# A change to a kernel

A Trainium2 kernel in raw Bass. Each change is traced through the code before it is run; then its result is given, and at the end why.

## The inputs

From the reference program:

~~~python
kernel_name = 'mk_adaln_ffn_d1_seqx_r8_2e0ff6'
~~~

The reference program's inputs, by name, type and shape:

~~~text
x: float32 [128, 32, 512]
itok_B_3_7: int32 [128]
L0_cond_A: float32 [8, 512, 16]
L0_cond_B: float32 [8, 16, 512]
L0_ffn_gate_w: int32 [1376, 512]
L0_ffn_gate_s: float32 [1376, 1]
L0_ffn_up_w: int32 [1376, 512]
L0_ffn_up_s: float32 [1376, 1]
L0_ffn_down_w: int32 [512, 1376]
L0_ffn_down_s: float32 [512, 1]
~~~

## The kernel

This version passes the check below. Parts that the changes do not touch are left out, as marked.

~~~python
from contextlib import ExitStack
import numpy as np
import concourse.bass as bass
from concourse import mybir
F32 = mybir.dt.float32
F32R = mybir.dt.float32r
BF16 = mybir.dt.bfloat16
I32 = mybir.dt.int32
ALU = mybir.AluOpType
ACT = mybir.ActivationFunctionType
AX = mybir.AxisListType
P = 128
NB, TOK, D = 128, 32, 512
NA, R = 8, 16
# ... lines 15 to 26 stand in the diff
IOTA, BNUM, IDENT, ADAPTER, WHI, WLO, SELHI, SELLO = 0, 1, 2, 3, 4, 5, 6, 7
NCONST = SELLO + 1
NSEL = NCONST - WHI
def blocks_of(width):
    return [(o, min(P, width - o)) for o in range(0, width, P)]
def constants():
# ... lines 33 to 36 left out
    src = np.arange(P)
    half, slot, rank = src // (SLOTS * R), src // R % SLOTS, src % R
    dst = np.arange(P)
# ... lines 40 to 43 left out
    put(SELHI, same & (slot[:, None] == 0) & (term // 2 == 0))
    put(SELLO, same & (slot[:, None] == 0) & (term // 2 == 1))
    put(IOTA, np.arange(P)[None, :])
    put(BNUM, np.arange(P)[:, None])
    put(ADAPTER, (src // R)[:, None])
    return k.astype(mybir.dt.np(BF16))
def reached(engine, sem, count):
    if not isinstance(count, int) or count > 0:
        engine.wait_ge(sem, count)
def over_groups(engine, group):
    for k in range(UNROLL):
# ... lines 55 to 65 stand in the diff
            return ctx.enter_context(nc.sbuf_tensor(name, shape, dt))
        def sem(name):
            return ctx.enter_context(nc.semaphore(name))
        kb = sb("consts_bf", [P, NCONST * P], BF16)
        kf = sb("consts_f32", [P, WHI * P], F32)
# ... lines 71 to 74 left out
        ident = kf[:, IDENT * P:(IDENT + 1) * P]
        adapter_of_row = kf[:, ADAPTER * P:ADAPTER * P + 1]
        def selector(n):
            return kr[:, (n - WHI) * P:(n - WHI + 1) * P]
        ids_col = sb("ids_col", [P, 1], I32)
        ids_row = sb("ids_row", [P, NB], I32)
        slot_col = sb("slot_col", [P, 1], I32)
        slot_row = sb("slot_row", [P, NB], I32)
        key_col = sb("key_col", [P, 1], F32)
        key_row = sb("key_row", [P, NB], F32)
        before = sb("before", [P, NB], F32)
        place = sb("place", [P, 1], F32)
        ids_f = sb("ids_f", [P, 1], F32)
        permute = sb("permute", [P, NB], F32)
        ids_wide = sb("ids_wide", [P, P], F32)
        order = sb("order", [1, NB], I32)
# ... lines 91 to 97 stand in the diff
        a_hi = sb("a_hi", [P, DC, P], F32R)
# ... lines 99 to 134 stand in the diff
        sort_consts_in = sem("sort_consts_in")
        consts_in, ids_in, a_in, b_in = sem("consts_in"), sem("ids_in"), sem("a_in"), sem("b_in")
        scales_in, down_scale_in = [sem(f"scales_in{n}") for n in range(2 * NC)], sem("down_scale_in")
        NW = 2 * NC + DC
        w_in = [sem(f"w_in{n}") for n in range(NW)]
        sort_step, consts_ready = sem("sort_step"), sem("consts_ready")
        permute_ready, sorted_ready, order_ready = sem("permute_ready"), sem("sorted_ready"), sem("order_ready")
        bt_ready, bt_copied = sem("bt_ready"), sem("bt_copied")
        a_split = sem("a_split")
        wt_ready, wt_copied = sem("wt_ready"), [sem("wt_copied_dve"), sem("wt_copied_act")]
# ... lines 145 to 164 stand in the diff
            return F, [(0, P)]
        def w_parts(n):
            width, tiles = w_block(n)
            full = sum(size == P for _, size in tiles)
            parts = [(P, 0, full * width)]
            if full < len(tiles):
                parts.append((tiles[-1][1], full * width, width))
            return parts
        ROUNDS = range(-1, 2 * NC)
        IN_ROUND = {n: [n + 1] for n in range(-1, 2 * NC - 1)} | {2 * NC - 1: []}
        for n in range(DC):
            IN_ROUND[2 * NC - 3 + min(n, 2)].append(2 * NC + n)
        WT_RING = len(wt_ps)
        WT = []
        WT_ROUND, WT_END = {}, {}
        for n in ROUNDS:
            start = len(WT)
            for b in IN_ROUND[n]:
                WT += [(b, q) for q in range(DC if b < 2 * NC else NC)]
                WT_END[b] = len(WT)
# ... lines 185 to 190 stand in the diff
        def copied_by(engine_no, count):
            return sum(dealt(m) == engine_no for m in range(count))
        def sel_copied_by(engine_no, count):
            return sum(e == engine_no for e in SEL_DEAL[:count])
        block = ctx.enter_context(nc.Block())
        @block.sync
        def _(sp):
            sp.dma_start(ids_row[:, :], ids.rearrange("(o b) -> o b", o=1).to_broadcast([P, NB])).then_inc(ids_in, 16)
            sp.dma_start(ids_col[:, :], ids.rearrange("(b o) -> b o", o=1)).then_inc(ids_in, 16)
            sp.dma_start(kb[:, 0:WHI * P], consts[:, 0:WHI * P]).then_inc(sort_consts_in, 16)
            sp.dma_start(a_f[:, :, :], lora_a.rearrange("i (p c) r -> p i (c r)", c=DC)).then_inc(a_in, 16)
# ... lines 202 to 244 stand in the diff
                for s in range(1, SLOTS):
                    for half in range(HALVES):
                        src = (half * SLOTS + s) * R
                        for term in range(TERMS):
                            dst = (half * TERMS + term) * R
                            part = ag_hi if term // 2 == 0 else ag_lo
                            sp.dma_start(ag_all[dst:dst + R, s * AGW:(s + 1) * AGW].bitcast(F32),
                                         part[src:src + R, :].bitcast(F32)).then_inc(slots_in, 16)
            def group(base, steps, k):
                first = isinstance(base, int) and base + k == 0
                if not first:
                    store_y(base, k, 1)
                if not (isinstance(base, int) and base + k + UNROLL - 1 >= NG):
# ... lines 258 to 267 stand in the diff
                if n >= NBF:
                    pool.wait_ge(wt_ready, WT_END[n - NBF])
                if n < 2 * NC:
                    src = gate_w if n % 2 == 0 else up_w
                    f0 = CHUNKS[n // 2][0]
                    for rows, c0, cols in w_parts(n):
                        r0, tiles = f0 + c0 // D * P, cols // D
                        pool.dma_start(w_bf[0:rows, n % NBF, c0:c0 + cols].rearrange("p (t d) -> p t d", t=tiles),
                                       src[r0:r0 + rows * tiles, :].rearrange("(t p) d -> p t d", t=tiles)).then_inc(w_in[n], 16)
                else:
                    r0 = (n - 2 * NC) * P
                    pool.dma_start(w_bf[:, n % NBF, 0:F], down_w[r0:r0 + P, :]).then_inc(w_in[n], 16)
            def part_slots(base, k, ahead):
                g, par = base + (k + ahead), (k + ahead) % 2
                mask = slot_mask[:, :, bass.ds(g * PER, PER)].unsqueeze(3).to_broadcast([P, SLOTS, PER, TOK])
                pool.wait_ge(w_copied, g + 1)
                nc.gpsimd.tensor_tensor(w_slot[:, par, :, :].rearrange("p s (j t) -> p s j t", j=PER),
# ... lines 285 to 293 stand in the diff
                if not (isinstance(base, int) and base + k + 1 == NG):
                    part_slots(base, k, 1)
                if not (isinstance(base, int) and base + k == 0):
                    add_residual(base, k, 1)
            over_groups(pool, group)
        def wt_copy(engine_no, engine, copy, m):
            n, q = WT[m]
            engine.wait_ge(wt_ready, m + 1)
            src = wt_ps[m % WT_RING]
            if n < 2 * NC:
                width = CHUNKS[n // 2][1]
                if n >= 2:
                    engine.wait_ge(ag_ready, n - 1)
                copy(gt[:, n % 2, q, 0:width], src[:, 0:width]).then_inc(wt_copied[engine_no], 1)
            else:
                c = n - 2 * NC
                tiles = blocks_of(CHUNKS[q][1])
                full = sum(size == P for _, size in tiles)
                k0 = CHUNKS[q][0] // P
                last = copy(down_t[:, k0:k0 + full, c * P:(c + 1) * P],
                            src[:, 0:full * P].rearrange("p (t d) -> p t d", t=full))
                if full < len(tiles):
                    size = tiles[-1][1]
                    last = copy(down_t[0:size, k0 + full, c * P:(c + 1) * P], src[0:size, full * P:(full + 1) * P])
                last.then_inc(wt_copied[engine_no], 1)
        def sel_copy(engine_no, engine, copy, n):
            engine.wait_ge(sel_ready, n + 1)
            width = CHUNKS[n // 2][1]
            copy(ag_all[:, ag_columns(n)], sel_ps[n % 2][:, 0:width]).then_inc(sel_copied[engine_no], 1)
# ... lines 323 to 325 left out
        def prepare(engine_no, engine, copy, ag_stage, ag_low, front):
            for n in ROUNDS:
# ... lines 328 to 337 left out
                if n >= 1:
                    if SEL_DEAL[n - 1] == engine_no:
                        sel_copy(engine_no, engine, copy, n - 1)
                ag_low(n)
        @block.scalar
        def _(act):
            def copy(dst, src):
                return nc.scalar.activation(dst, src, ACT.Copy)
            act.wait_ge(sort_consts_in, 16)
            nc.scalar.activation(silu[:, 0, 0:1], kb[:, IDENT * P:IDENT * P + 1], ACT.Silu).then_inc(table_in, 1)
            act.wait_ge(table_in, 1)
            def ag_stage(n):
                if 0 <= n < 2 * NC:
# ... lines 351 to 397 stand in the diff
            def then(instruction):
                steps[0] += 1
                instruction.then_inc(sort_step, 1)
                dve.wait_ge(sort_step, steps[0])
            nc.vector.memset(warm[:, :], 0.0).then_inc(warm_ready, 1)
            dve.wait_ge(ids_in, 32)
            then(nc.vector.tensor_scalar(slot_row[:, :], ids_row[:, :], SLOTS - 1, None, ALU.bitwise_and))
            then(nc.vector.tensor_scalar(slot_col[:, :], ids_col[:, :], SLOTS - 1, None, ALU.bitwise_and))
            dve.wait_ge(sort_consts_in, 16)
            then(nc.vector.tensor_copy(kf[:, :], kb[:, 0:WHI * P]))
            then(nc.vector.scalar_tensor_tensor(key_row[:, :], slot_row[:, :], float(NB), iota, ALU.mult, ALU.add))
# ... lines 409 to 413 left out
            nc.vector.tensor_scalar(permute[:, :], iota, place[:, 0:1], None, ALU.is_equal).then_inc(permute_ready, 1)
# ... lines 415 to 417 left out
            then(nc.vector.tensor_copy(hi, a_by_chunk))
            nc.vector.tensor_tensor(lo, a_by_chunk, hi, ALU.subtract).then_inc(a_split, 1)
            def take_order():
                dve.wait_ge(sorted_ready, 1)
                nc.vector.tensor_copy(order[:, :], sort_ps[0:1, 0:NB])
                nc.vector.tensor_copy(sorted_ids[:, :], sort_ps[:, NB:2 * NB]).then_inc(order_ready, 1)
                dve.wait_ge(consts_in, 16)
                nc.vector.tensor_copy(kr[:, :], kb[:, WHI * P:NCONST * P]).then_inc(consts_ready, 1)
            def routes_and_masks():
                nc.vector.tensor_scalar(adapter_mask[:, :], sorted_ids[:, :], adapter_of_row, None, ALU.is_equal)
                then(nc.vector.tensor_scalar(slots_wide[:, :], sorted_ids[:, :], SLOTS - 1, None, ALU.bitwise_and))
# ... lines 429 to 439 stand in the diff
                    dve.wait_ge(scales_in[n], 16)
# ... lines 441 to 447 stand in the diff
                    return
                par, width = n % 2, CHUNKS[n // 2][1]
                dve.wait_ge(ag_hi_ready, n + 1)
                nc.vector.tensor_tensor(ag_lo[:, ag_columns(n)], ag[:, par, 0:width], ag_hi[:, ag_columns(n)],
                                        ALU.subtract).then_inc(ag_lo_ready, 1)
            def split_u(base, k, ahead):
                g = base + (k + ahead)
                mask = adapter_mask[:, bass.ds(g * PER, PER)].unsqueeze(2).to_broadcast([P, PER, TOK])
                src = u_ps.rearrange("p (j t) -> p j t", j=PER)
                dve.wait_ge(u_ready, g + 1)
                reached(dve, u_split, g)
                nc.vector.tensor_tensor(um[:, :].rearrange("p (j t) -> p j t", j=PER), src, mask, ALU.mult).then_inc(um_ready, 1)
                reached(dve, w_ready, g)
                dve.wait_ge(um_ready, g + 1)
                nc.vector.tensor_copy(u_hi[:, :], um[:, :]).then_inc(u_hi_ready, 1)
                dve.wait_ge(u_hi_ready, g + 1)
                nc.vector.tensor_tensor(u_lo[:, :], um[:, :], u_hi[:, :], ALU.subtract).then_inc(u_split, 1)
            def front(n):
                if n == FRONT - 1:
                    dve.wait_ge(order_ready, 1)
                    routes_and_masks()
                elif n == FRONT + 1:
                    split_u(0, 0, 0)
# ... lines 471 to 509 stand in the diff
                pe.wait_ge(permute_ready, 1)
                nc.tensor.matmul(sort_ps[:, 0:NB], batch_no, permute[:, :], start=True, stop=True)
                nc.tensor.matmul(sort_ps[:, NB:2 * NB], ids_wide[:, :], permute[:, :], start=True, stop=True)\
                  .then_inc(sorted_ready, 1)
            def wt_transposes(m):
                n, q = WT[m]
                if q == 0:
                    pe.wait_ge(w_in[n], 16 * len(w_parts(n)))
# ... lines 518 to 520 left out
                dst = wt_ps[m % WT_RING]
                if n < 2 * NC:
                    for t, (o, size) in enumerate(blocks_of(CHUNKS[n // 2][1])):
                        rows = w_bf[0:size, n % NBF, t * D:(t + 1) * D].rearrange("f (p c) -> f c p", c=DC)
                        last = nc.tensor.transpose(dst[:, o:o + size], rows[:, q, :], ident_bf[0:size, 0:size])
                else:
                    for t, (o, size) in enumerate(blocks_of(CHUNKS[q][1])):
                        at = CHUNKS[q][0] + o
                        last = nc.tensor.transpose(dst[0:size, t * P:(t + 1) * P], w_bf[:, n % NBF, at:at + size],
                                                   ident_bf)
                last.then_inc(wt_ready, 1)
            def ag_products(n):
                if n == 0:
                    pe.wait_ge(a_split, 1)
                width = CHUNKS[n // 2][1]
# ... lines 536 to 538 left out
                for q in range(DC):
                    for part in (a_lo, a_hi):
                        last = nc.tensor.matmul(ag_ps[:, 0:width], part[:, q, :], gt[:, n % 2, q, 0:width],
                                                start=(q == 0 and part is a_lo), stop=(q == DC - 1 and part is a_hi))
                last.then_inc(ag_ready, 1)
            def spread(n):
                width = CHUNKS[n // 2][1]
                if n == 0:
                    pe.wait_ge(consts_ready, 1)
                pe.wait_ge(ag_lo_ready, n + 1)
                if n == 0:
                    pe.wait_ge(order_ready, 1)
                if n >= 2:
                    pe.wait_ge(sel_copied[SEL_DEAL[n - 2]], sel_copied_by(SEL_DEAL[n - 2], n - 1))
# ... lines 553 to 575 stand in the diff
            def front(n):
                if n == FRONT - 1:
                    pe.wait_ge(b_in, 16)
                    for c in range(DC):
                        last = nc.tensor.transpose(bank[6][:, c * P:(c + 1) * P], b_nat[:, c * P:(c + 1) * P], ident)
# ... lines 581 to 591 stand in the diff
                nc.tensor.matmul(ag_ps[:, :], warm[:, 0:P], warm[:, :], start=True, stop=True)
            pe.wait_ge(sort_consts_in, 16)
            for n in ROUNDS:
# ... lines 595 to 597 left out
                if n == -1:
                    sort_products()
                if 0 <= n < 2 * NC:
# ... lines 601 to 687 stand in the diff
    from concourse.bass_utils import run_bass_kernel_spmd
    arrays = {"x_in_dram": x, "ids_dram": itok_B_3_7, "lora_a_dram": L0_cond_A, "lora_b_dram": L0_cond_B,
              "gate_w_dram": L0_ffn_gate_w, "gate_s_dram": L0_ffn_gate_s, "up_w_dram": L0_ffn_up_w,
# ... lines 691 to 694 left out
    aps = [nc.dram_tensor(name, a.shape, mybir.dt.from_np(a.dtype), kind="ExternalInput").ap() for name, a in arrays.items()]
    out = nc.dram_tensor("out_dram", (NB, TOK, D), F32, kind="ExternalOutput").ap()
# ... lines 697 to 699 left out
~~~

## The check

Each version is built for the chip and then run in the instruction-level simulator with its race detector on. The run must end, and the outputs must be finite and agree with the reference within bounds. A version can fail by a data race, a semaphore race, a deadlock, NaN or inf, wrong values, a read of memory that it has not written, or a refusal by the build. The simulator fills memory that was never written with NaN and refuses most reads of bytes that still belong to an earlier tile.

## Change 1, to the kernel above

~~~diff
--- before.py
+++ after.py
@@ -15,12 +15,18 @@
 F = 1376
 HALVES, SLOTS = 2, 4
 TERMS = 4
-PER = P // TOK
+PER = 8
 NG = NB // PER
+GT = PER * TOK
+TILES = GT // P
+TB = P // TOK
 DC = D // P
 CW = 512
 CHUNKS = [(c, min(CW, F - c)) for c in range(0, F, CW)]
 NC = len(CHUNKS)
+BLOCKS = [(f, min(P, F - f)) for f in range(0, F, P)]
+SB = CW // GT
+NS = -(-len(BLOCKS) // SB)
 AGW = 2 * F
 WARMUP = 10
 UNROLL = 4
@@ -55,11 +61,11 @@
         group(0, 0, k)
     with engine.Fori(1, NG // UNROLL - 1) as turn:
         base = engine.snap(turn * UNROLL)
-        steps = engine.snap(turn * (UNROLL * NC))
+        steps = engine.snap(turn * (UNROLL * NS))
         for k in range(UNROLL):
             group(base, steps, k)
     for k in range(UNROLL):
-        group(NG - UNROLL, (NG - UNROLL) * NC, k)
+        group(NG - UNROLL, (NG - UNROLL) * NS, k)
 def program(nc, x, ids, lora_a, lora_b, gate_w, gate_s, up_w, up_s, down_w, down_s, consts, out):
     with ExitStack() as ctx:
         def sb(name, shape, dt):
@@ -91,7 +97,6 @@
         sorted_ids = sb("sorted_ids", [P, NB], I32)
         routes = sb("routes", [1, NG, 2], I32)
         slots_wide = sb("slots_wide", [P, NB], I32)
-        slots_past = sb("slots_past", [P, NB], F32)
         slot_mask = sb("slot_mask", [P, SLOTS, NB], F32)
         adapter_mask = sb("adapter_mask", [P, NB], F32)
         a_f = sb("a_f", [P, NA, DC * R], F32)
@@ -99,36 +104,39 @@
         a_lo = sb("a_lo", [P, DC, P], F32R)
         b_nat = sb("b_nat", [P, D], F32)
         bt = sb("bt", [P, DC, P], F32)
-        scales = sb("scales", [P, AGW], F32)
         down_scale = sb("down_scale", [P, D], F32)
-        NBF = 6
+        NBF = 5
         w_bf = sb("w_bf", [P, NBF, 4 * D], BF16)
         gt = sb("gt", [P, 2, DC, CW], F32R)
-        ag = sb("ag", [P, 2, CW], F32)
         ag_hi = sb("ag_hi", [P, AGW], F32R)
         ag_lo = sb("ag_lo", [P, AGW], F32R)
         ag_all = sb("ag_all", [P, SLOTS * AGW], F32R)
         down_t = sb("down_t", [P, len(blocks_of(F)), D], F32R)
-        x_in = sb("x_in", [P, UNROLL, D], F32)
-        xt = sb("xt", [P, D], F32)
-        um = sb("um", [P, P], F32)
-        u_hi = sb("u_hi", [P, P], F32R)
-        u_lo = sb("u_lo", [P, P], F32R)
-        w = sb("w", [P, 2, P], F32R)
-        w_slot = sb("w_slot", [P, 2, SLOTS, P], F32R)
+        ag_cur = [ag_hi, ag_lo]
+        x_in = sb("x_in", [P, UNROLL * TILES, D], F32)
+        xt = sb("xt", [P, DC, GT], F32)
+        um = sb("um", [P, GT], F32)
+        u_hi = sb("u_hi", [P, GT], F32R)
+        u_lo = sb("u_lo", [P, GT], F32R)
+        w = sb("w", [P, 2, GT], F32R)
+        w_slot = sb("w_slot", [P, 2, SLOTS, GT], F32R)
         silu = sb("silu", [P, 2, CW], F32)
         h = sb("h", [P, 2, CW], F32)
         h_hi = sb("h_hi", [P, 2, CW], F32R)
         h_lo = sb("h_lo", [P, 2, CW], F32R)
-        y = sb("y", [P, 2, D], F32)
+        Y_RING = 2 * TILES
+        y = sb("y", [P, Y_RING, D], F32)
+        ag = h
+        scales = y
         bank = [ctx.enter_context(nc.psum_tensor(f"bank{n}", [P, CW], F32)) for n in range(8)]
         gate_ps, up_ps = [bank[0], bank[2]], [bank[1], bank[3]]
-        ht_ps, y_ps = bank[4], [bank[5], bank[7]]
-        xt_ps, u_ps, w_ps = bank[6], bank[6][:, 0:P], bank[6][:, P:2 * P]
+        y_ps = [bank[4], bank[5]]
+        xt_ps, u_ps, w_ps = [bank[6], bank[7]], bank[6][:, 0:GT], bank[7][:, 0:GT]
         wt_ps = [bank[m][:, 0:CW // 2].bitcast(BF16) for m in (0, 1, 2, 4)]
         ag_ps = bank[3]
         sel_ps = [bank[5], bank[7]]
         sort_ps = bank[7]
+        first_w_ps = bank[6][:, GT:2 * GT]
         warm = sb("warm", [P, CW], BF16)
         warm_ready = sem("warm_ready")
         table_in = sem("table_in")
@@ -145,20 +153,29 @@
         ag_ready, ag_scaled, ag_hi_ready, ag_lo_ready = sem("ag_ready"), sem("ag_scaled"), sem("ag_hi_ready"), sem("ag_lo_ready")
         sel_ready, sel_copied = sem("sel_ready"), [sem("sel_copied_dve"), sem("sel_copied_act")]
         slots_in = sem("slots_in")
-        x_loaded = [sem(f"x_loaded{k}") for k in range(UNROLL)]
+        x_loaded = [sem(f"x_loaded{k}") for k in range(UNROLL * TILES)]
+        ag_in = [sem("ag_in0"), sem("ag_in1")]
         xt_ready, xt_copied = sem("xt_ready"), sem("xt_copied")
         u_ready, um_ready, u_hi_ready, u_split = sem("u_ready"), sem("um_ready"), sem("u_hi_ready"), sem("u_split")
         w_ready, w_copied = sem("w_ready"), sem("w_copied")
         parts_ready = sem("parts_ready")
         gu_ready, silu_ready, h_ready = sem("gu_ready"), sem("silu_ready"), sem("h_ready")
-        ht_ready, hi_ready, lo_ready = sem("ht_ready"), sem("hi_ready"), sem("lo_ready")
+        hi_ready, lo_ready = sem("hi_ready"), sem("lo_ready")
         down_done, y_scaled, res_ready = sem("down_done"), sem("y_scaled"), sem("res_ready")
         last_res_ready = sem("last_res_ready")
-        y_stored = [sem("y_stored0"), sem("y_stored1")]
+        y_stored = [sem(f"y_stored{n}") for n in range(Y_RING)]
         SLOT_DMAS = (SLOTS - 1) * HALVES * TERMS
         def ag_columns(n):
             f0, width = CHUNKS[n // 2]
             return slice(n % 2 * F + f0, n % 2 * F + f0 + width)
+        def step_blocks(c):
+            return [(b, c * SB + b, BLOCKS[c * SB + b][1]) for b in range(min(SB, len(BLOCKS) - c * SB))]
+        def used(buffer, par, c):
+            blocks = step_blocks(c)
+            return buffer[0:blocks[0][2], par, 0:len(blocks) * GT]
+        def used_ps(ps, c):
+            blocks = step_blocks(c)
+            return ps[0:blocks[0][2], 0:len(blocks) * GT]
         def w_block(n):
             if n < 2 * NC:
                 return D, blocks_of(CHUNKS[n // 2][1])
@@ -185,6 +202,7 @@
             WT_ROUND[n] = range(start, min(start + WT_RING, len(WT))), range(min(start + WT_RING, len(WT)), len(WT))
         DEAL = (1, 1, 1, 1) + (0, 1, 1, 0, 1, 1, 0, 1) * 4
         SEL_DEAL = (0, 1, 0, 1, 1, 0)
+        U_STEP, W_STEP = 3, 4
         FRONT = 3
         def dealt(m):
             return DEAL[m]
@@ -202,43 +220,54 @@
             sp.dma_start(kb[:, WHI * P:NCONST * P], consts[:, WHI * P:NCONST * P]).then_inc(consts_in, 16)
             def load_scales(n):
                 (f0, width), src = CHUNKS[n // 2], gate_s if n % 2 == 0 else up_s
-                sp.dma_start(scales[:, ag_columns(n)], src[f0:f0 + width, :].rearrange("f o -> o f").to_broadcast([P, width]))\
+                if n >= Y_RING:
+                    sp.wait_ge(ag_scaled, n - Y_RING + 1)
+                sp.dma_start(scales[:, n % Y_RING, 0:width], src[f0:f0 + width, :].rearrange("f o -> o f").to_broadcast([P, width]))\
                   .then_inc(scales_in[n], 16)
             load_scales(0)
             rows_in = x.rearrange("b n d -> (b n) d")
             rows_out = out.rearrange("b n d -> (b n) d")
-            held = {use: [sp.alloc_register(f"{use}{j}") for j in range(PER)] for use in ("loaded_batch", "stored_batch")}
-            def batches_of(g, use):
-                sp.load(held[use], order[0:1, bass.ds(g * PER, PER)])
+            held = {use: [sp.alloc_register(f"{use}{j}") for j in range(TB)] for use in ("loaded_batch", "stored_batch")}
+            copied_slot = sp.alloc_register("copied_slot")
+            def batches_of(tile, use):
+                sp.load(held[use], order[0:1, bass.ds(tile * TB, TB)])
                 return [sp.snap(r, min_val=0, max_val=NB - 1) for r in held[use]]
             def load_x(base, k, ahead):
-                slot = (k + ahead) % UNROLL
-                batches = batches_of(base + (k + ahead), "loaded_batch")
-                if not (isinstance(base, int) and base + k + ahead < UNROLL):
-                    sp.wait_ge(res_ready, base + (k + ahead + 1 - UNROLL))
-                for j, b in enumerate(batches):
-                    sp.dma_start(x_in[j * TOK:(j + 1) * TOK, slot, :], rows_in[bass.ds(b * TOK, TOK), :]).then_inc(x_loaded[slot], 16)
+                for t in range(TILES):
+                    slot = (k + ahead) % UNROLL * TILES + t
+                    tile = (base + (k + ahead)) * TILES + t
+                    batches = batches_of(tile, "loaded_batch")
+                    if not isinstance(tile, int) or tile >= UNROLL * TILES:
+                        sp.wait_ge(res_ready, tile - (UNROLL * TILES - 1))
+                    for j, b in enumerate(batches):
+                        sp.dma_start(x_in[j * TOK:(j + 1) * TOK, slot, :], rows_in[bass.ds(b * TOK, TOK), :]).then_inc(x_loaded[slot], 16)
             def store_y(base, k, back, last=False):
-                g = base + (k - back)
-                half = (k - back) % 2
-                batches = batches_of(g, "stored_batch")
-                if last:
-                    sp.wait_ge(last_res_ready, 1)
-                else:
-                    sp.wait_ge(res_ready, g + 1)
-                for j, b in enumerate(batches):
-                    sp.dma_start(rows_out[bass.ds(b * TOK, TOK), :], y[j * TOK:(j + 1) * TOK, half, :]).then_inc(y_stored[half], 16)
-            sp.wait_ge(w_in[0], 16 * len(w_parts(0)))
-            load_scales(1)
-            sp.dma_start(b_nat[:, :], lora_b.rearrange("i r d -> (i r) d")).then_inc(b_in, 16)
-            load_scales(2)
+                for t in range(TILES):
+                    tile = (base + (k - back)) * TILES + t
+                    slot = (k - back) % 2 * TILES + t
+                    batches = batches_of(tile, "stored_batch")
+                    if last:
+                        sp.wait_ge(last_res_ready, t + 1)
+                    else:
+                        sp.wait_ge(res_ready, tile + 1)
+                    for j, b in enumerate(batches):
+                        sp.dma_start(rows_out[bass.ds(b * TOK, TOK), :], y[j * TOK:(j + 1) * TOK, slot, :]).then_inc(y_stored[slot], 16)
             sp.wait_ge(order_ready, 1)
             for k in range(UNROLL - 1):
                 load_x(0, 0, k)
-                if k == 0:
-                    for n in range(3, 2 * NC):
-                        load_scales(n)
+                if k < 2:
+                    load_scales(k + 3)
+            load_scales(2 * NC - 1)
             sp.dma_start(down_scale[:, :], down_s.rearrange("d o -> o d").to_broadcast([P, D])).then_inc(down_scale_in, 16)
+            def copy_slot(base, steps, k):
+                g, par = base + (k + 1), (k + 1) % 2
+                sp.load([copied_slot], routes[0:1, bass.ds(g, 1), 0:1])
+                slot = sp.snap(copied_slot, min_val=0, max_val=SLOTS - 1)
+                sp.wait_ge(gu_ready, steps + k * NS)
+                if isinstance(g, int) and g == 2:
+                    sp.wait_ge(slots_in, 16 * SLOT_DMAS)
+                    sp.wait_ge(sel_ready, 2 * NC)
+                sp.dma_start(ag_cur[par][:, :].bitcast(F32), ag_all[:, bass.ds(slot * AGW, AGW)].bitcast(F32)).then_inc(ag_in[par], 16)
             def fill_slots():
                 sp.wait_ge(ag_hi_ready, 2 * NC)
                 sp.wait_ge(ag_lo_ready, 2 * NC)
@@ -258,10 +287,12 @@
                     load_x(base, k, UNROLL - 1)
                 if first:
                     fill_slots()
+                elif not (isinstance(base, int) and base + k + 1 >= NG):
+                    copy_slot(base, steps, k)
             over_groups(sp, group)
             store_y(NG - UNROLL, UNROLL - 1, 0, last=True)
-            for half in range(2):
-                sp.wait_ge(y_stored[half], 16 * PER * NG // 2)
+            for slot in range(Y_RING):
+                sp.wait_ge(y_stored[slot], 16 * TB * NG // 2)
         @block.gpsimd
         def _(pool):
             for n in range(NW):
@@ -285,9 +316,10 @@
                                         w[:, par, :].rearrange("p (j t) -> p j t", j=PER).unsqueeze(1)
                                         .to_broadcast([P, SLOTS, PER, TOK]), mask, ALU.mult).then_inc(parts_ready, 1)
             def add_residual(base, k, back):
-                half, slot = (k - back) % 2, (k - back) % UNROLL
-                pool.wait_ge(y_scaled, base + (k - back + 1))
-                nc.gpsimd.tensor_tensor(y[:, half, :], y[:, half, :], x_in[:, slot, :], ALU.add).then_inc(res_ready, 1)
+                for t in range(TILES):
+                    slot, x_slot = (k - back) % 2 * TILES + t, (k - back) % UNROLL * TILES + t
+                    pool.wait_ge(y_scaled, (base + (k - back)) * TILES + (t + 1))
+                    nc.gpsimd.tensor_tensor(y[:, slot, :], y[:, slot, :], x_in[:, x_slot, :], ALU.add).then_inc(res_ready, 1)
             pool.wait_ge(order_ready, 2)
             part_slots(0, 0, 0)
             def group(base, steps, k):
@@ -351,47 +383,51 @@
                     width = CHUNKS[n // 2][1]
                     act.wait_ge(ag_scaled, n + 1)
                     copy(ag_hi[:, ag_columns(n)], ag[:, n % 2, 0:width]).then_inc(ag_hi_ready, 1)
-            def copy_xt(g):
-                act.wait_ge(xt_ready, g + 1)
+            def copy_xt(base, k, ahead, t, ps):
+                g = base + (k + ahead)
+                act.wait_ge(xt_ready, g * TILES + (t + 1))
                 reached(act, u_ready, g)
-                copy(xt[:, :], xt_ps[:, :]).then_inc(xt_copied, 1)
-            def copy_w(g, par):
+                copy(xt[:, :, t * P:(t + 1) * P], ps[:, :].rearrange("p (c m) -> p c m", c=DC)).then_inc(xt_copied, 1)
+            def copy_w(base, steps, k, ahead, ps):
+                g, par = base + (k + ahead), (k + ahead) % 2
                 act.wait_ge(w_ready, g + 1)
-                reached(act, gu_ready, NC * (g - 1))
+                if steps is not None:
+                    reached(act, gu_ready, steps + k * NS)
                 reached(act, parts_ready, g - 1)
-                copy(w[:, par, :], w_ps).then_inc(w_copied, 1)
+                copy(w[:, par, :], ps).then_inc(w_copied, 1)
             def front(n):
                 if n == FRONT - 1:
                     act.wait_ge(bt_ready, 1)
                     copy(bt[:, :, :].rearrange("p c m -> p (c m)"), bank[6][:, :]).then_inc(bt_copied, 1)
                 elif n == FRONT:
-                    copy_xt(0)
+                    copy_xt(0, 0, 0, 0, bank[6])
+                elif n == FRONT + 1:
+                    copy_xt(0, 0, 0, 1, bank[6])
                 elif n == FRONT + 2:
-                    copy_w(0, 0)
+                    copy_w(0, None, 0, 0, first_w_ps)
             prepare(1, act, copy, ag_stage, lambda n: None, front)
-            def split_hi(s, par):
-                act.wait_ge(ht_ready, s + 1)
-                reached(act, down_done, s - 1)
-                copy(h_hi[:, par, :], ht_ps[:, :]).then_inc(hi_ready, 1)
+            def split_hi(s, par, c):
+                act.wait_ge(h_ready, s + 1)
+                reached(act, down_done, (s - 1) * TILES)
+                copy(used(h_hi, par, c), used(h, par, c)).then_inc(hi_ready, 1)
             def group(base, steps, k):
                 g = base + k
                 final = isinstance(base, int) and g + 1 == NG
-                for c in range(NC):
-                    s, par = steps + (k * NC + c), (NC * k + c) % 2
+                for c in range(NS):
+                    s, par = steps + (k * NS + c), (NS * k + c) % 2
                     if isinstance(s, int) and s == 0:
                         last_sel_copy(1, act, copy)
-                    if c == 0 and not final:
-                        copy_xt(g + 1)
-                    if c == 2 and not final:
-                        copy_w(g + 1, (k + 1) % 2)
-                    width = CHUNKS[c][1]
+                    if c - 1 in range(TILES) and not final:
+                        copy_xt(base, k, 1, c - 1, xt_ps[c - 1])
+                    if c == W_STEP + 1 and not final:
+                        copy_w(base, steps, k, 1, w_ps)
                     act.wait_ge(gu_ready, s + 1)
                     reached(act, h_ready, s - 1)
-                    nc.scalar.activation(silu[:, par, 0:width], gate_ps[par][:, 0:width], ACT.Silu).then_inc(silu_ready, 1)
+                    nc.scalar.activation(used(silu, par, c), used_ps(gate_ps[par], c), ACT.Silu).then_inc(silu_ready, 1)
                     if not (isinstance(s, int) and s == 0):
-                        split_hi(s - 1, 1 - par)
+                        split_hi(s - 1, 1 - par, (c - 1) % NS)
             over_groups(act, group)
-            split_hi(NG * NC - 1, (NG * NC - 1) % 2)
+            split_hi(NG * NS - 1, (NG * NS - 1) % 2, NS - 1)
         @block.vector
         def _(dve):
             steps = [0]
@@ -429,11 +465,8 @@
                 by_group = slots_wide[0:1, :].rearrange("o (g j) -> o g j", j=PER)
                 nc.vector.tensor_copy(routes[:, :, 0], by_group[:, :, 0])
                 nc.vector.tensor_tensor(routes[:, :, 1], by_group[:, :, PER - 1], by_group[:, :, 0], ALU.subtract)
-                wide = slots_wide[:, :].rearrange("p (g j) -> p g j", j=PER)
-                then(nc.vector.tensor_tensor(slots_past[:, :].rearrange("p (g j) -> p g j", j=PER), wide,
-                                             wide[:, :, 0:1].to_broadcast([P, NG, PER]), ALU.subtract))
                 for n in range(SLOTS):
-                    last = nc.vector.tensor_scalar(slot_mask[:, n, :], slots_past[:, :], float(n), None, ALU.is_equal)
+                    last = nc.vector.tensor_scalar(slot_mask[:, n, :], slots_wide[:, :], float(n), None, ALU.is_equal)
                 last.then_inc(order_ready, 1)
             def ag_stage(n):
                 if 0 <= n < 2 * NC:
@@ -441,7 +474,7 @@
                     width = CHUNKS[n // 2][1]
                     dve.wait_ge(ag_ready, n + 1)
                     reached(dve, ag_lo_ready, n - 1)
-                    nc.vector.tensor_tensor(ag[:, n % 2, 0:width], ag_ps[:, 0:width], scales[:, ag_columns(n)],
+                    nc.vector.tensor_tensor(ag[:, n % 2, 0:width], ag_ps[:, 0:width], scales[:, n % Y_RING, 0:width],
                                             ALU.mult).then_inc(ag_scaled, 1)
             def ag_low(n):
                 if not 0 <= n < 2 * NC:
@@ -471,39 +504,39 @@
             take_order()
             prepare(0, dve, nc.vector.tensor_copy, ag_stage, ag_low, front)
             dve.wait_ge(down_scale_in, 16)
-            def split_lo(s, par):
+            def split_lo(s, par, c):
                 dve.wait_ge(hi_ready, s + 1)
-                nc.vector.tensor_tensor(h_lo[:, par, :], ht_ps[:, :], h_hi[:, par, :], ALU.subtract).then_inc(lo_ready, 1)
+                nc.vector.tensor_tensor(used(h_lo, par, c), used(h, par, c), used(h_hi, par, c), ALU.subtract).then_inc(lo_ready, 1)
             def scale_y(base, k, back):
-                g, half = base + (k - back), (k - back) % 2
-                dve.wait_ge(down_done, NC * (g + 1))
-                if not isinstance(g, int) or g >= 2:
-                    dve.wait_ge(y_stored[half], 8 * PER * (base + (k - back - half)))
-                nc.vector.tensor_tensor(y[:, half, :], y_ps[half][:, :], down_scale[:, :], ALU.mult).then_inc(y_scaled, 1)
+                for t in range(TILES):
+                    tile, slot = (base + (k - back)) * TILES + t, (k - back) % 2 * TILES + t
+                    dve.wait_ge(down_done, (base + (k - back)) * (NS * TILES) + ((NS - 1) * TILES + t + 1))
+                    if not isinstance(tile, int) or tile >= Y_RING:
+                        dve.wait_ge(y_stored[slot], 16 * TB // Y_RING * (tile - slot))
+                    nc.vector.tensor_tensor(y[:, slot, :], y_ps[t][:, :], down_scale[:, :], ALU.mult).then_inc(y_scaled, 1)
             def group(base, steps, k):
                 g = base + k
                 final = isinstance(base, int) and g + 1 == NG
-                for c in range(NC):
-                    s, par = steps + (k * NC + c), (NC * k + c) % 2
+                for c in range(NS):
+                    s, par = steps + (k * NS + c), (NS * k + c) % 2
                     if isinstance(s, int) and s == 0:
                         last_sel_copy(0, dve, nc.vector.tensor_copy)
-                    if c == 1 and not final:
+                    if c == U_STEP + 1 and not final:
                         split_u(base, k, 1)
                     if c == 2 and not (isinstance(g, int) and g == 0):
                         scale_y(base, k, 1)
-                    width = CHUNKS[c][1]
                     dve.wait_ge(silu_ready, s + 1)
-                    reached(dve, ht_ready, s - 1)
-                    nc.vector.tensor_tensor(h[:, par, 0:width], silu[:, par, 0:width], up_ps[par][:, 0:width],
-                                            ALU.mult).then_inc(h_ready, 1)
+                    reached(dve, lo_ready, s - 1)
+                    nc.vector.tensor_tensor(used(h, par, c), used(silu, par, c), used_ps(up_ps[par], c), ALU.mult).then_inc(h_ready, 1)
                     if not (isinstance(s, int) and s == 0):
-                        split_lo(s - 1, 1 - par)
+                        split_lo(s - 1, 1 - par, (c - 1) % NS)
             over_groups(dve, group)
-            split_lo(NG * NC - 1, (NG * NC - 1) % 2)
+            split_lo(NG * NS - 1, (NG * NS - 1) % 2, NS - 1)
             scale_y(NG - UNROLL, UNROLL - 1, 0)
-            half, slot = (NG - 1) % 2, (NG - 1) % UNROLL
-            dve.wait_ge(y_scaled, NG)
-            nc.vector.tensor_tensor(y[:, half, :], y[:, half, :], x_in[:, slot, :], ALU.add).then_inc(last_res_ready, 1)
+            for t in range(TILES):
+                slot, x_slot = (NG - 1) % 2 * TILES + t, (NG - 1) % UNROLL * TILES + t
+                dve.wait_ge(y_scaled, (NG - 1) * TILES + t + 1)
+                nc.vector.tensor_tensor(y[:, slot, :], y[:, slot, :], x_in[:, x_slot, :], ALU.add).then_inc(last_res_ready, 1)
         @block.tensor
         def _(pe):
             def sort_products():
@@ -553,23 +586,21 @@
                 dst = sel_ps[n % 2][:, 0:width]
                 nc.tensor.matmul(dst, selector(SELHI), ag_hi[:, ag_columns(n)], start=True, stop=False)
                 nc.tensor.matmul(dst, selector(SELLO), ag_lo[:, ag_columns(n)], start=False, stop=True).then_inc(sel_ready, 1)
-            def transpose_x(base, k, ahead):
-                g, slot = base + (k + ahead), (k + ahead) % UNROLL
-                pe.wait_ge(x_loaded[slot], 16 * (base + (k + ahead - slot)) + 16 * PER)
+            def transpose_x(base, k, ahead, t, ps):
+                slot = (k + ahead) % UNROLL * TILES + t
+                pe.wait_ge(x_loaded[slot], 16 * TB // UNROLL * (base + (k + ahead) - (k + ahead) % UNROLL) + 16 * TB)
                 for c in range(DC):
-                    last = nc.tensor.transpose(xt_ps[:, c * P:(c + 1) * P], x_in[:, slot, c * P:(c + 1) * P], ident)
+                    last = nc.tensor.transpose(ps[:, c * P:(c + 1) * P], x_in[:, slot, c * P:(c + 1) * P], ident)
                 last.then_inc(xt_ready, 1)
             def down_ranks(g):
-                pe.wait_ge(xt_copied, g + 1)
+                pe.wait_ge(xt_copied, g * TILES + TILES)
                 for c in range(DC):
-                    last = nc.tensor.matmul(u_ps, bt[:, c, :], xt[:, c * P:(c + 1) * P], start=(c == 0), stop=(c == DC - 1))
+                    last = nc.tensor.matmul(u_ps, bt[:, c, :], xt[:, c, :], start=(c == 0), stop=(c == DC - 1))
                 last.then_inc(u_ready, 1)
-            def spread_u(g):
-                if isinstance(g, int) and g == 0:
-                    pe.wait_ge(consts_ready, 1)
+            def spread_u(g, ps):
                 pe.wait_ge(u_split, g + 1)
-                nc.tensor.matmul(w_ps, selector(WHI), u_hi[:, :], start=True, stop=False)
-                nc.tensor.matmul(w_ps, selector(WLO), u_lo[:, :], start=False, stop=True).then_inc(w_ready, 1)
+                nc.tensor.matmul(ps, selector(WHI), u_hi[:, :], start=True, stop=False)
+                nc.tensor.matmul(ps, selector(WLO), u_lo[:, :], start=False, stop=True).then_inc(w_ready, 1)
             routes_held = [[pe.alloc_register(f"route{par}{n}") for n in range(2)] for par in range(2)]
             def load_route(g, par):
                 pe.load(routes_held[par], routes[0:1, bass.ds(g, 1), :])
@@ -581,11 +612,11 @@
                     last.then_inc(bt_ready, 1)
                 elif n == FRONT:
                     pe.wait_ge(bt_copied, 1)
-                    transpose_x(0, 0, 0)
+                    transpose_x(0, 0, 0, 0, bank[6])
                 elif n == FRONT + 1:
                     down_ranks(0)
                 elif n == FRONT + 2:
-                    spread_u(0)
+                    spread_u(0, first_w_ps)
                     load_route(0, 0)
             pe.wait_ge(warm_ready, 1)
             for _ in range(WARMUP):
@@ -601,87 +632,103 @@
                     ag_products(n)
                 for m in WT_ROUND[n][1]:
                     wt_transposes(m)
+                if n == FRONT:
+                    pe.wait_ge(xt_copied, 1)
+                    transpose_x(0, 0, 0, 1, bank[6])
                 if n >= 1:
                     spread(n - 1)
             def spread_in_place(c):
                 for e in range(2):
-                    pe.wait_ge(sel_copied[e], sel_copied_by(e, 2 * (c + 1)))
+                    pe.wait_ge(sel_copied[e], sel_copied_by(e, 2 * (c * SB * P // CW + 1)))
                     pe.wait_ge(wt_copied[e], copied_by(e, len(WT) - 2 if c == 0 else len(WT)))
-            def gate_up(base, s, k, c, route):
-                g, par = base + k, (NC * k + c) % 2
-                f0, width = CHUNKS[c]
+                if c == 1:
+                    for e in range(2):
+                        pe.wait_ge(sel_copied[e], sel_copied_by(e, 2 * NC))
+            def gate_up(base, steps, k, c, route):
+                g, s, par = base + k, steps + (k * NS + c), (NS * k + c) % 2
                 first_slot, meets = route
-                def products(lhs, slot, start, stop):
-                    for kind, dst in ((0, gate_ps[par]), (1, up_ps[par])):
-                        at = slot * AGW + (kind * F + f0)
-                        last = nc.tensor.matmul(dst[:, 0:width], lhs, ag_all[:, bass.ds(at, width)], start=start, stop=stop)
+                def products(ag, at, rhs, start, stop):
+                    for b, n, size in step_blocks(c):
+                        f0 = BLOCKS[n][0]
+                        for kind, dst in ((0, gate_ps[par]), (1, up_ps[par])):
+                            col = at + kind * F + f0
+                            last = nc.tensor.matmul(dst[0:size, b * GT:(b + 1) * GT], ag[:, col:col + size], rhs,
+                                                    start=start, stop=stop)
                     if stop:
                         last.then_inc(gu_ready, 1)
-                with pe.If(meets == 0):
+                def passes(slots):
+                    reached(pe, h_ready, s - 1)
+                    if c == 0:
+                        pe.wait_ge(parts_ready, g + 1)
+                    for n in slots:
+                        products(ag_all, n * AGW, w_slot[:, k % 2, n, :], n == slots[0], n == slots[-1])
+                def one_slot(ag):
+                    reached(pe, h_ready, s - 1)
                     if c == 0:
                         pe.wait_ge(w_copied, g + 1)
-                    products(w[:, k % 2, :], first_slot, True, True)
+                        if ag is not ag_all:
+                            pe.wait_ge(ag_in[k % 2], 8 * (base + (k - k % 2)))
+                    products(ag, 0, w[:, k % 2, :], True, True)
+                if isinstance(g, int) and g < 2:
+                    with pe.If(first_slot + meets == 0):
+                        one_slot(ag_all)
+                    with pe.Else():
+                        if s == 0:
+                            pe.wait_ge(slots_in, 16 * SLOT_DMAS)
+                        passes(range(SLOTS))
+                    return
+                with pe.If(meets == 0):
+                    one_slot(ag_cur[k % 2])
                 with pe.Else():
+                    with pe.If(meets == 1):
+                        with pe.If(first_slot == 0):
+                            passes((0, 1))
+                        with pe.Else():
+                            with pe.If(first_slot == 1):
+                                passes((1, 2))
+                            with pe.Else():
+                                passes((2, 3))
+                    with pe.Else():
+                        passes(range(SLOTS))
+            def down(g, s, par, c):
+                pe.wait_ge(lo_ready, s + 1)
+                blocks = step_blocks(c)
+                for t in range(TILES):
                     if c == 0:
-                        pe.wait_ge(parts_ready, g + 1)
-                    with pe.If(meets == 1):
-                        for n in range(2):
-                            products(w_slot[:, k % 2, n, :], (first_slot + n) % SLOTS, n == 0, n == 1)
-                    with pe.Else():
-                        for n in range(SLOTS):
-                            products(w_slot[:, k % 2, n, :], (first_slot + n) % SLOTS, n == 0, n == SLOTS - 1)
-            def transpose_h(s, par, c):
-                pe.wait_ge(h_ready, s + 1)
-                reached(pe, lo_ready, s)
-                for o, size in blocks_of(CHUNKS[c][1]):
-                    last = nc.tensor.transpose(ht_ps[0:size, o:o + P], h[:, par, o:o + size], ident)
-                last.then_inc(ht_ready, 1)
-            def down(g, half, s, par, c):
-                if c == 0:
-                    reached(pe, y_scaled, g - 1)
-                tiles = blocks_of(CHUNKS[c][1])
-                for o, size in tiles:
-                    n = (CHUNKS[c][0] + o) // P
-                    for part in (h_lo, h_hi):
-                        last = nc.tensor.matmul(y_ps[half][:, :], part[0:size, par, o:o + P], down_t[0:size, n, :],
-                                                start=(n == 0 and part is h_lo),
-                                                stop=(c == NC - 1 and o == tiles[-1][0] and part is h_hi))
-                last.then_inc(down_done, 1)
+                        reached(pe, y_scaled, (g - 1) * TILES + (t + 1))
+                    for b, n, size in blocks:
+                        for part in (h_lo, h_hi):
+                            last = nc.tensor.matmul(y_ps[t][:, :], part[0:size, par, b * GT + t * P:b * GT + (t + 1) * P],
+                                                    down_t[0:size, n, :], start=(n == 0 and part is h_lo),
+                                                    stop=(n == len(BLOCKS) - 1 and part is h_hi))
+                    last.then_inc(down_done, 1)
             def group(base, steps, k):
                 g = base + k
                 final = isinstance(base, int) and g + 1 == NG
                 first = isinstance(base, int) and g == 0
                 route = [pe.snap(r, min_val=0, max_val=SLOTS - 1) for r in routes_held[k % 2]]
-                if isinstance(base, int) and g < UNROLL - 1:
-                    with pe.If(route[0] + route[1] > 0):
-                        pe.wait_ge(slots_in, 16 * SLOT_DMAS)
-                elif isinstance(base, int) and g == UNROLL - 1:
-                    pe.wait_ge(slots_in, 16 * SLOT_DMAS)
-                for c in range(NC):
-                    s, par = steps + (k * NC + c), (NC * k + c) % 2
-                    if c == 1 and not final:
-                        down_ranks(g + 1)
-                    if c == 2 and not final:
-                        spread_u(g + 1)
+                for c in range(NS):
+                    s, par = steps + (k * NS + c), (NS * k + c) % 2
                     if first:
                         spread_in_place(c)
-                    gate_up(base, s, k, c, route)
-                    if c == 0 and not final:
-                        transpose_x(base, k, 1)
+                    gate_up(base, steps, k, c, route)
+                    if not final:
+                        if c in range(TILES):
+                            transpose_x(base, k, 1, c, xt_ps[c])
+                        if c == 1:
+                            load_route(g + 1, (k + 1) % 2)
+                        if c == U_STEP:
+                            down_ranks(g + 1)
+                        if c == W_STEP + 0:
+                            spread_u(g + 1, w_ps)
                     if first and c == 0:
                         spread(2 * NC - 1)
-                    if c == 1 and not final:
-                        load_route(g + 1, (k + 1) % 2)
-                    if not (first and c == 0):
-                        transpose_h(s - 1, 1 - par, (c - 1) % NC)
                     if not (first and c < 2):
-                        down(g if c == 2 else g - 1, (k + (c == 2) + 1) % 2, s - 2, par, (c - 2) % NC)
+                        down(g if c >= 2 else g - 1, s - 2, par, (c - 2) % NS)
             over_groups(pe, group)
-            S = NG * NC
-            transpose_h(S - 1, (S - 1) % 2, NC - 1)
-            down(NG - 1, (NG - 1) % 2, S - 2, S % 2, NC - 2)
-            pe.wait_ge(lo_ready, S)
-            down(NG - 1, (NG - 1) % 2, S - 1, (S - 1) % 2, NC - 1)
+            S = NG * NS
+            down(NG - 1, S - 2, S % 2, NS - 2)
+            down(NG - 1, S - 1, (S - 1) % 2, NS - 1)
 def kernel(x, itok_B_3_7, L0_cond_A, L0_cond_B, L0_ffn_gate_w, L0_ffn_gate_s, L0_ffn_up_w, L0_ffn_up_s,
            L0_ffn_down_w, L0_ffn_down_s):
     import concourse.bacc as bacc
~~~

### Trace

1. Hunks in order.
- Constants: PER 4 to 8, so NG=16, GT=256, TILES=2, TB=4; BLOCKS has 11 entries (last width 96), SB=2, NS=6.
- `over_groups`: steps are counted in NS.
- Buffers: `slots_past` and the wide `scales` go, NBF becomes 5, `ag = h`, `scales = y`, `ag_cur = [ag_hi, ag_lo]`; `x_in`, `xt`, `w`, `w_slot`, `y` grow.
- Banks: `y_ps` on 4 and 5, `xt_ps` on 6 and 7, `u_ps` in 6, `w_ps` in 7, `first_w_ps` in 6.
- Semaphores: `ag_in` is added, `ht_ready` goes, `x_loaded` becomes 8 and `y_stored` 4.
- SP: `load_scales` uses a ring of 4, loads and stores go per tile, four lines before `order_ready` are deleted, `copy_slot` is added.
- Pool: residual per tile. ACT: `copy_xt`, `copy_w`, `split_hi`.
- DVE: masks use absolute slots, `ag` reads the scales ring, `split_lo`, `scale_y`, final residual.
- PE: transposed gate/up products, new route branches, `transpose_h` removed, `down` per tile.

2. Space, in bytes per partition. kb, kf, kr (kr taken as four fp32 selectors): 6144. Eight 512-byte rows: 4096. routes 128, slots_wide 512, slot_mask 2048, adapter_mask 512, five small columns 20: running sum 13460. a_f, a_hi, a_lo, b_nat, bt, down_scale 12288: 25748. w_bf 20480: 46228. gt 16384: 62612. ag_hi and ag_lo 22016: 84628. ag_all 44032: 128660. down_t 22528: 151188. x_in 16384: 167572. xt 4096, um/u_hi/u_lo 3072, w 2048, w_slot 8192: 184980. silu, h, h_hi, h_lo 16384: 201364. y 8192: 209556. warm 1024: 210580. The Trainium skill's SBUF page gives about 208 KiB usable, 212992. About 2.4 KB remain, so the total closes apart from padding of the small columns.

3. Scales ring. `scales[:, n % Y_RING, 0:width]` is written by load n and read by DVE stage n. Load 4 reuses slot 0 and waits `ag_scaled >= 1`; load 5 reuses slot 1 and waits `ag_scaled >= 2`. The reuse is ordered, provided each n from 0 to 5 is loaded.

4. Is each n loaded? New SP stream: `load_scales(0)`, then the definitions, then `sp.wait_ge(order_ready, 1)`. In `for k in range(UNROLL - 1)`, `if k < 2: load_scales(k + 3)` issues 3 and 4. Then `load_scales(2 * NC - 1)` issues 5. The issued set is {0, 3, 4, 5}. The old stream had `load_scales(1)` and `load_scales(2)` ahead of the `order_ready` wait; both lines carry a minus sign, and no added line calls them. So `scales_in[1]` and `scales_in[2]` have no increment.

5. Does a stage wait on them? The kept DVE line `dve.wait_ge(scales_in[n], 16)` stands in `ag_stage`, for 0 <= n < 6. At n=1 the semaphore is 0 and stays 0. DVE stops before incrementing `ag_scaled` a second time.

6. The deleted group also held `sp.dma_start(b_nat[:, :], lora_b.rearrange(...)).then_inc(b_in, 16)`. Is it reissued? The kept SP opening issues ids_row, ids_col, kb, a_f, then kb's second half; the added lines contain no `b_nat`. The Pool part loads weights only. PE still runs `pe.wait_ge(b_in, 16)` in `front(n)` at n = FRONT - 1 = 2. That wait cannot be met either. Could an omitted line supply it? The omitted lines are unchanged, and the deleted DMA alone already gave the full 16 that PE waits for; the same holds for `scales_in[1]` and its 16. No printed line supplies either.

7. Could the hunk be merely a move whose added half is elsewhere? Its header states 43 old lines and 54 new ones. Counting context plus additions from `sp.dma_start(kb[:, WHI * P:...` to the second wait of `fill_slots` gives exactly 54, with no hidden line. The loss stands.

8. State at the stop. SP: `order_ready` reaches 1 from `take_order`, so the x loads run; load 3 has no wait; load 4 waits `ag_scaled >= 1`, which stage 0 gives. Load 5 waits `ag_scaled >= 2`, which needs DVE stage 1, which needs `scales_in[1]`. SP stops there. DVE stops in stage 1. PE can go only a little further, since products for n=2 need the earlier `ag` stages. ACT waits on `ag_scaled >= 2` for its own `ag_hi` stage 1. All four stop for good.

9. Does anything fail before this? Aliases: `ag = h` is used only by the `ag` stages so far, and `y` only by scales. Stage 0 writes ag half 0 from bank 3 after `ag_ready >= 1`. ACT's copy to `ag_hi` waits `ag_scaled >= 1`. Load 4 into slot 0 follows the same semaphore. Warm-up and sort products are unchanged. The weight ring at NBF=5 waits `WT_END[n - NBF]`, which follows the constant. No race is met in that stretch.

10. Remaining counts, briefly. `x_loaded`: group 4 waits 16*4+64=128, two uses of 64 each. `y_stored`: tile 4, slot 0 waits 16*(4-0)=64, one use of four DMAs. `ag_in`: g=2 waits 16, g=3 waits 8*(3-1)=16, g=4 waits 32; all match one copy per two groups. `copy_slot` for g+1 waits `gu_ready >= 6g`, so group g-1 has finished reading the same half.

11. h ring: `h` at s waits `lo_ready >= s-1`, which covers split s-2, and `lo_ready` follows `hi_ready`. `h_hi` at s waits `down_done >= 2(s-1)`, which covers down s-2. Bank 7: `spread(5)` writes it in group 0 at c=0; at c=1 `spread_in_place` waits for every selector copy before the x transpose. Bank 6: the transpose for g+1 follows `spread_u`'s wait on `u_split`, which follows the um read. Final step width: `used` takes 96 rows and 256 columns for c=5, and `down` reads the same 96. These close.

12. Operands. `ag_cur[par][:, :].bitcast(F32)` is a DMA of equal dtype on both sides. A matmul into `dst[0:96, 0:256]` lies in one bank. The two blocks sharing bank 0 with `start=True` each use disjoint columns. In the multi-slot passes the second block's start clears the first block's bits over the shared bank. The order in `passes` is slot outer, block inner: block 0 start, block 1 start, then slot 1 on block 0 with its bit clear. By the Trainium skill's PSUM page that write overwrites instead of adding. So a mixed-slot group would also lose its first partial sum of block 0. This lies in the main loop, behind the stop of step 8.

13. Weighing. Two faults: the missing `load_scales(1)`, `load_scales(2)` and `b_nat` load, certain on every schedule and met in the prologue; and the lost partial sum of step 12, met later and never reached. The forecast is a hang, with DVE waiting on `scales_in[1]`, SP on `ag_scaled >= 2`, and no producer left.

Verdict before the run: it deadlocks (chance of passing: 3 in 100).

### Result

The version deadlocked.

~~~text
DeadlockException: Deadlock detected!
simulate(): machine quiescent with 14 timeline(s) still parked — deadlock:
  The program has branches, so an instruction said to be still to come may never run.
  Core 0: DVE is stuck at I-3190 (EventSemaphore, just before kernel.py:477): scales_in1 (Sem108) is 0 and must be >= 16. Nothing found on this core adds to it.
  Core 0: PE is stuck at I-4048 (Matmult, kernel.py:611): b_in (Sem106) is 0 and must be >= 16. Nothing found on this core adds to it.
  Core 0: ACT is stuck at I-2400 (Activation, kernel.py:377): ag_scaled (Sem136) is 1 and must be >= 2. DVE I-3191 (TensorTensor, kernel.py:477) would add 1, but comes 1 instruction after I-3190, where DVE is stuck; 4 more instructions would add to it.
  Core 0: PL is stuck at I-2232 (DMACopy, kernel.py:310): wt_ready (Sem132) is 16 and must be >= 20. PE I-4070 (Matmult, kernel.py:558) would add 1, but comes 18 instructions after I-4048, where PE is stuck; 19 more instructions would add to it.
  Core 0: SP is stuck at I-285 (DMACopy, kernel.py:225): a
~~~

## Trying a fix

Steps 4 to 6 found it: DVE waits on `scales_in1`, 0 of 16, and PE on `b_in`, 0 of 16; each lost its only DMA. The repair restores them. Step 12's cleared bits are cured by blocks outermost, and some mixed groups also need the missing `ag_in` and `slots_in` waits.

~~~diff
--- before.py
+++ after.py
@@ -253,4 +253,8 @@
                     for j, b in enumerate(batches):
                         sp.dma_start(rows_out[bass.ds(b * TOK, TOK), :], y[j * TOK:(j + 1) * TOK, slot, :]).then_inc(y_stored[slot], 16)
+            sp.wait_ge(w_in[0], 16 * len(w_parts(0)))
+            load_scales(1)
+            sp.dma_start(b_nat[:, :], lora_b.rearrange("i r d -> (i r) d")).then_inc(b_in, 16)
+            load_scales(2)
             sp.wait_ge(order_ready, 1)
             for k in range(UNROLL - 1):
@@ -648,34 +652,33 @@
                 g, s, par = base + k, steps + (k * NS + c), (NS * k + c) % 2
                 first_slot, meets = route
-                def products(ag, at, rhs, start, stop):
+                def products(terms):
                     for b, n, size in step_blocks(c):
                         f0 = BLOCKS[n][0]
-                        for kind, dst in ((0, gate_ps[par]), (1, up_ps[par])):
-                            col = at + kind * F + f0
-                            last = nc.tensor.matmul(dst[0:size, b * GT:(b + 1) * GT], ag[:, col:col + size], rhs,
-                                                    start=start, stop=stop)
-                    if stop:
-                        last.then_inc(gu_ready, 1)
+                        for i, (ag, at, rhs) in enumerate(terms):
+                            for kind, dst in ((0, gate_ps[par]), (1, up_ps[par])):
+                                col = at + kind * F + f0
+                                last = nc.tensor.matmul(dst[0:size, b * GT:(b + 1) * GT], ag[:, col:col + size], rhs,
+                                                        start=(i == 0), stop=(i == len(terms) - 1))
+                    last.then_inc(gu_ready, 1)
                 def passes(slots):
                     reached(pe, h_ready, s - 1)
                     if c == 0:
                         pe.wait_ge(parts_ready, g + 1)
-                    for n in slots:
-                        products(ag_all, n * AGW, w_slot[:, k % 2, n, :], n == slots[0], n == slots[-1])
+                    products([(ag_all, n * AGW, w_slot[:, k % 2, n, :]) for n in slots])
                 def one_slot(ag):
                     reached(pe, h_ready, s - 1)
                     if c == 0:
                         pe.wait_ge(w_copied, g + 1)
-                        if ag is not ag_all:
-                            pe.wait_ge(ag_in[k % 2], 8 * (base + (k - k % 2)))
-                    products(ag, 0, w[:, k % 2, :], True, True)
+                    products([(ag, 0, w[:, k % 2, :])])
                 if isinstance(g, int) and g < 2:
                     with pe.If(first_slot + meets == 0):
                         one_slot(ag_all)
                     with pe.Else():
-                        if s == 0:
+                        if c == 0:
                             pe.wait_ge(slots_in, 16 * SLOT_DMAS)
                         passes(range(SLOTS))
                     return
+                if c == 0:
+                    pe.wait_ge(ag_in[k % 2], 8 * (base + (k - k % 2)))
                 with pe.If(meets == 0):
                     one_slot(ag_cur[k % 2])
~~~

The restored DMAs supply every missing increment. Blocks outermost finish one block's sum before the next `start` clears the bank. Waiting on `ag_in` in mixed groups too orders successive copies into one half, and orders PE behind `slots_in`; group 1 now waits for slots itself. Counts stay at one copy per two groups, and no buffer grows. The risk left is the main loop, which the deadlocked run never reached, and the left-out lines of `prepare`. Chance of passing: 80 in 100.

The patched version passed the check.

The pass confirms the restored loads and a main loop whose values agree; the patched version was not run on a chip. It cures the fault and keeps the change. No run tested the `ag_in` and `slots_in` hunks alone, so "also need" is argued from the code. In mixed groups PE now waits at c=0 for a copy that they do not read; the wait is there for the order of the copies and of `slots_in`.

## Why change 1 failed

The deciding rule comes from the code: a `wait_ge` whose semaphore is still below its value is met only if some instruction still adds to that semaphore. Before the change the deleted SP lines supplied `scales_in[1]`, `b_in` and `scales_in[2]`, the last being a wait that DVE never reached. A chip would hang too: the Trainium skill's page on debugging hangs lists unsatisfiable semaphore waits as a cause.

Two further orders rest on the code, not on a failing run. A mixed group read `ag_all` without waiting on `ag_in`, so where two mixed groups follow each other, two copies into one half of `ag_cur` had no wait between them, and a later write is not ordered after an earlier one even in one ring. The `slots_in` wait at `s == 0` stood in group 0 alone, and there only where its route was not zero; before the change groups 0 to 2 waited when their route was not zero, and group 3 always.

The trace in hindsight. The forecast was right. Steps 4 and 5 decided it, and step 6 found the independent `b_in` stop. Step 8's reason for PE, products for n=2 needing earlier stages, rested on left-out lines; the message shows PE at `b_in`. Its list of four stopped engines leaves out Pool, also parked.

Step 12's second fault was never run by itself, since the failing version stopped before it. By the rule that it quotes the fault is real, and the patched version lacks it, since each block's terms end before the next block's `start`. Step 10 matched the `ag_in` counts but did not ask whether a mixed group waits on them; in the failing version only `one_slot` did. Step 13's count of two faults therefore falls short for some routes: the missing `ag_in` wait, where two mixed groups follow each other, and the missing `slots_in` wait in groups 1 and 2, where group 0 did not take its own, were faults of the code too, also behind the stop.

To carry over. When a rewrite of a load sequence deletes DMA calls, list every index still issued and match each remaining `wait_ge` to an increment. Where two column blocks share a PSUM bank and quadrant, check that no `start=True` falls while the other block's accumulation is open: end that accumulation first, or give `start=True` only to the first matmul issued there. Where a wait stands in one branch, check what orders the other.
